# A change to a kernel

A Trainium2 kernel in raw Bass. Each change is traced through the code before it is run; then its result is given, and at the end why.

## The inputs

From the reference program:

~~~python
kernel_name = 'mk_lm_tower_d2_tok_ids256_r4_13b78b'
~~~

The reference program's inputs, by name, type and shape:

~~~text
x: int32 [16, 512]
L0_tok_W: float32 [64, 4360]
L0_attn_Wq: float32 [64, 64]
L0_attn_Wk: float32 [64, 64]
L0_attn_Wv: float32 [64, 64]
L0_ffn_Wr: float32 [64, 8]
L0_ffn_br: float32 [8]
L0_ffn_W1: float32 [8, 64, 128]
L0_ffn_b1: float32 [8, 128]
L0_ffn_W2: float32 [8, 128, 64]
L0_ffn_b2: float32 [8, 64]
L0_ffn_gamma: float32 [64]
L0_ffn_beta: float32 [64]
L1_attn_w_qkv: float32 [64, 768]
L1_attn_b_qkv: float32 [768]
L1_attn_w_proj: float32 [256, 64]
L1_attn_b_proj: float32 [64]
L1_attn_scale: float32 [1, 8, 1, 1]
L1_attn_mem_k: float32 [8, 4, 32]
L1_attn_mem_v: float32 [8, 4, 32]
L1_ffn_route_id: int32 [64]
L1_ffn_Wi: float32 [128, 64]
L1_ffn_bi: float32 [128]
L1_ffn_Wr: float32 [2, 16, 128, 128]
L1_ffn_br: float32 [2, 16, 128]
L1_ffn_Ws: float32 [2, 1, 128, 128]
L1_ffn_bs: float32 [2, 1, 128]
L1_ffn_Wo: float32 [64, 128]
L1_ffn_bo: float32 [64]
~~~

## The kernel

This version passes the check below. Parts that the changes do not touch are left out, as marked.

~~~python
from contextlib import ExitStack, contextmanager
import concourse.bass as bass
from concourse import mybir
F32 = mybir.dt.float32
I32 = mybir.dt.int32
U32 = mybir.dt.uint32
ALU = mybir.AluOpType
ACT = mybir.ActivationFunctionType
AX = mybir.AxisListType
P = 128
B, S, D = 16, 512, 64
T = S // P
# ... lines 13 to 19 left out
R, HID = 16, 128
# ... lines 21 to 27 left out
PAIRS = B // 2
# ... lines 29 to 81 left out
def setup(nc, a, t):
    with phase(nc) as (ctx, take):
# ... lines 84 to 91 left out
        sem = lambda name: take(nc.alloc_semaphore(name))
        loaded, cleared, made = sem("loaded"), sem("cleared"), sem("made")
# ... lines 94 to 121 left out
        def _(sp):
            sp.dma_start(t["token_ids"][:, :], a["token_ids"]).then_inc(ids_loaded, 16)
            for dst, src in loads[0::2]:
                sp.dma_start(dst, src).then_inc(loaded, 16)
            sp.wait_ge(loaded, 16 * len(loads))
        @block.gpsimd
        def _(pool):
            nc.gpsimd.memset(t["ident"][:, :], 0.0).then_inc(cleared, 1)
            nc.gpsimd.memset(t["ones_row"][:, :], 1.0)
            nc.gpsimd.memset(t["minus_half"][:, :], -0.5)
            pool.wait_ge(cleared, 1)
            nc.gpsimd.affine_select(out=t["ident"][:, :], in_=t["ident"][:, :], compare_op=ALU.not_equal,
                                    fill=1.0, base=0, pattern=[[-1, P]], channel_multiplier=1).then_inc(made, 1)
            pool.wait_ge(made, 1)
# ... lines 136 to 160 left out
        def _(dve):
# ... lines 162 to 171 left out
            dve.wait_ge(made, 1)
# ... lines 173 to 176 left out
def attention0(nc, a, t):
    with phase(nc) as (ctx, take):
# ... lines 179 to 182 left out
        def sem(name):
            return [take(nc.alloc_semaphore(f"a_{name}{u}")) for u in range(2)]
# ... lines 185 to 192 left out
        xT, mixT = sb("xT", [P, S]), sb("mixT", [P, S])
# ... lines 194 to 199 left out
        cleared = take(nc.alloc_semaphore("a_cleared"))
# ... lines 201 to 203 left out
        xT_ps, xT_sb, mix_ps, mix_sb = sem("xT_ps"), sem("xT_sb"), sem("mix_ps"), sem("mix_sb")
# ... lines 205 to 207 left out
        x2T_ps, x2T_saved = sem("x2T_ps"), sem("x2T_saved")
        oT_ps, oT_sb = sem("oT_ps"), sem("oT_sb")
        chain = take(nc.alloc_semaphore("a_chain"))
# ... lines 211 to 213 left out
        def _(pool):
# ... lines 215 to 222 left out
                    nc.gpsimd.indirect_dma_start(
                        out=gathered_rows[u][:, j, :], out_offset=None, in_=a["table"],
                        in_offset=bass.IndirectOffsetOnAxis(ap=ids[u][:, j:j + 1].bitcast(U32), axis=0),
                    ).then_inc(gathered[u], 16)
            def reciprocal_root(k, u, ready, done, number):
                pool.wait_ge(ready[u], number)
                nc.gpsimd.tensor_tensor(rstd[k][u][:, :], var_eps[k][u][:, :], t["minus_half"][:, :], ALU.pow) \
                    .then_inc(done[u], 1)
            def turn(i, ahead, front):
                if front:
                    for u in range(2):
                        reciprocal_root(0, u, var1, rstd1, i + 2)
                if ahead:
                    gather(i + 2, 0)
                for u in range(2):
                    reciprocal_root(1, u, var2, rstd2, i + 1)
                    pool.wait_ge(h_added[u], i + 2)
                    pool.sem_inc(gate["pool"], 1)
                    nc.gpsimd.tensor_copy(t["hidden"][:, bass.ds(i * (2 * T) + u * T, T), :], h[u][:, :, :]) \
                        .then_inc(h_saved[u], 1)
                for u in range(2):
                    pool.wait_ge(x2_ready[u], i + 1)
                    pool.sem_inc(gate["pool"], 1)
                    nc.gpsimd.tensor_copy(t["normed"][:, bass.ds(i * (2 * T) + u * T, T), :], x2[u][:, :, :]) \
                        .then_inc(x2_saved[u], 1)
                if ahead:
                    gather(i + 2, 1)
            for u in range(2):
                pool.sem_inc(h_saved[u], 1)
                pool.sem_inc(x2_saved[u], 1)
                pool.sem_inc(ids_ready[u], 1)
            for u in range(2):
                reciprocal_root(0, u, var1, rstd1, 1)
            for u in range(2):
                gather(1, u)
            with pool.Fori(0, PAIRS - 2) as i:
                turn(i, True, True)
            turn(PAIRS - 2, False, True)
            turn(PAIRS - 1, False, False)
        @block.vector
        def _(dve):
            count = [0]
            def link(ins):
                count[0] += 1
                ins.then_inc(chain, 1)
                dve.wait_ge(chain, count[0])
            def variance(k, u, x):
                for j in range(T):
                    last = nc.vector.bn_stats(stats[k][u][:, j, :], x[u][:, j, :])
                link(last)
                for j in range(T):
                    last = nc.vector.bn_aggr(mean_var[k][u][:, j, :], stats[k][u][:, j, :])
                link(last)
                return nc.vector.tensor_scalar(var_eps[k][u][:, :], mean_var[k][u][:, :, 1], EPS, None, ALU.add)
            def normalise(k, dst, x, u):
                for j in range(T):
                    last = nc.vector.tensor_scalar(dst[u][:, j, :], x[u][:, j, :], mean_var[k][u][:, j, 0:1],
                                                   rstd[k][u][:, j:j + 1], ALU.subtract, ALU.mult)
                return last
            def front(i, u, first=False):
                if not first:
                    dve.wait_ge(gathered[u], i * (16 * T))
                    dve.sem_inc(gate["dve"], 1)
                dve.wait_ge(embedded_saved[u], i + 1)
                dve.sem_inc(gate["dve"], 1)
                nc.vector.tensor_tensor(embedded[u][:, :, :], gathered_rows[u][:, :, :],
                                        spread(not_pad[:, bass.ds(i * (2 * T) + u * T, T)], D), ALU.mult) \
                    .then_inc(rows_used[u], 1)
                dve.wait_ge(rows_used[u], i + 2)
                dve.sem_inc(gate["dve"], 1)
                variance(0, u, embedded).then_inc(var1[u], 1)
            def norm1(i, u):
                dve.wait_ge(rstd1[u], i + 1)
                normalise(0, xn, embedded, u).then_inc(xn_ready[u], 1)
            def turn(i, ahead):
                for k in range(T):
                    for u in range(2):
                        dve.wait_ge(score_ps[u], i * T + k + 1)
                        nc.vector.tensor_reduce(neg_max[u][:, k:k + 1], ps_sc[u][k % 2][:, :], AX.X, ALU.max,
                                                negate=True).then_inc(max_ready[u], 1)
# ... lines 303 to 317 stand in the diff
                    dve.wait_ge(embedded_saved[u], i + 2)
                    dve.sem_inc(gate["dve"], 1)
                    dve.wait_ge(o_ps[u], i + 1)
                    dve.sem_inc(gate["dve"], 1)
                    nc.vector.tensor_tensor(h[u][:, :, :], ps_vo[u][:, 0:T * D].rearrange("p (k d) -> p k d", k=T),
                                            t["hidden"][:, bass.ds(i * (2 * T) + u * T, T), :], ALU.add).then_inc(h_added[u], 1)
                    dve.wait_ge(h_added[u], i + 2)
                    dve.sem_inc(gate["dve"], 1)
                    variance(1, u, h).then_inc(var2[u], 1)
                for u in range(2):
                    dve.wait_ge(rstd2[u], i + 1)
                    dve.sem_inc(gate["dve"], 1)
                    dve.wait_ge(x2_saved[u], i + 1)
                    normalise(1, x2, h, u).then_inc(x2_ready[u], 1)
                dve.sem_clear(chain)
                count[0] = 0
# ... lines 334 to 345 stand in the diff
            count[0] = 0
            with dve.Fori(0, PAIRS - 1) as i:
                turn(i, True)
            turn(PAIRS - 1, False)
        @block.tensor
        def _(pe):
            def to_features(u, x):
# ... lines 353 to 361 stand in the diff
                    pe.wait_ge(xT_sb[u], i + 1)
# ... lines 363 to 374 stand in the diff
                            pe.wait_ge(mix_sb[u], i + 1)
                        if k >= 2:
# ... lines 377 to 384 stand in the diff
                        last = nc.tensor.matmul(ps_x[u][:, :], values[u][:, k, :], weights[u][:, k, :],
                                                start=(k == 0), stop=(k == T - 1))
                    last.then_inc(oT_ps[u], 1)
                for u in range(2):
                    pe.wait_ge(oT_sb[u], i + 1)
                    pe.sem_inc(gate["pe"], 1)
                    for j in range(T):
# ... lines 392 to 412 stand in the diff
                for u in range(2):
                    act.wait_ge(xT_ps[u], i + 1)
                    nc.scalar.activation(xT[u][0:D, :], ps_x[u][:, :], ACT.Copy).then_inc(xT_sb[u], 1)
                for u in range(2):
                    act.wait_ge(mix_ps[u], i + 1)
                    nc.scalar.activation(mixT[u][0:D, :], ps_x[u][:, :], ACT.Copy).then_inc(mix_sb[u], 1)
            def save_embedded(i, u):
                act.wait_ge(var1[u], i + 1)
                act.sem_inc(gate["act"], 1)
                nc.scalar.activation(t["hidden"][:, bass.ds(i * (2 * T) + u * T, T), :], embedded[u][:, :, :], ACT.Copy) \
                    .then_inc(embedded_saved[u], 1)
            def weigh(i, ahead):
                for k in range(T):
                    for u in range(2):
                        act.wait_ge(max_ready[u], i * T + k + 1)
                        nc.scalar.activation(weights[u][:, k, :], ps_sc[u][k % 2][:, :], ACT.Exp,
                                             bias=neg_max[u][:, k:k + 1], accum_out=weight_sum[u][:, k:k + 1]) \
                            .then_inc(exp_ready[u], 1)
# ... lines 431 to 436 stand in the diff
            def tail(i):
                for u in range(2):
                    act.wait_ge(x2T_ps[u], i + 1)
                    act.sem_inc(gate["act"], 1)
                    nc.scalar.activation(t["normedT"][0:D, bass.ds(i * (2 * S) + u * S, S)], ps_x[u][:, :], ACT.Copy,
                                         accum_out=t["token_sums"][:, bass.ds(i * 2 + u, 1)]) \
                        .then_inc(x2T_saved[u], 1)
            for u in range(2):
                act.sem_inc(x2T_saved[u], 1)
                act.sem_inc(embedded_saved[u], 1)
            act.wait_ge(cleared, 2)
            for u in range(2):
                save_embedded(0, u)
# ... lines 450 to 456 stand in the diff
def router(nc, t):
    with phase(nc) as (ctx, take):
        def sb(name, shape, dt=F32):
            return ctx.enter_context(nc.sbuf_tensor("r_" + name, shape, dt))
        means = sb("means", [D, B])
        load_rows = sb("load_rows", [B, B])
        top, neg_top, total, inv = sb("top", [B, 1]), sb("neg_top", [B, 1]), sb("total", [B, 1]), sb("inv", [B, 1])
        probs, shrink = sb("probs", [B, E0]), sb("shrink", [B, E0])
        best, best_at = sb("best", [B, 8]), sb("best_at", [B, 8], U32)
        pair = sb("pair", [B, 2])
        gate_row = sb("gate_row", [1, 2 * B])
        ps_logits = ctx.enter_context(nc.psum_tensor("r_logits", [B, E0], F32))
        ps_loads = ctx.enter_context(nc.psum_tensor("r_loads", [B, E0], F32))
        ps_gates = ctx.enter_context(nc.psum_tensor("r_gates", [P, 2 * B], F32))
        sem = lambda name: take(nc.alloc_semaphore("r_" + name))
        means_ready, logits_ps, steps, exps = sem("means_ready"), sem("logits_ps"), sem("steps"), sem("exps")
        probs_ready, loads_ps, pair_ready, rows_in = sem("probs_ready"), sem("loads_ps"), sem("pair_ready"), sem("rows_in")
        max_ready, gates_ps = sem("max_ready"), sem("gates_ps")
        block = ctx.enter_context(nc.Block())
        @block.tensor
        def _(pe):
            pe.wait_ge(means_ready, 1)
            nc.tensor.matmul(ps_logits[:, :], means[:, :], t["w_route"][:, :], start=True, stop=False)
            nc.tensor.matmul(ps_logits[:, :], t["ones_row"][:, 0:B], t["b_route"][:, :], start=False, stop=True) \
                .then_inc(logits_ps, 1)
            pe.wait_ge(probs_ready, 1)
            nc.tensor.matmul(ps_loads[:, :], load_rows[:, :], probs[:, :], start=True, stop=True).then_inc(loads_ps, 1)
            pe.wait_ge(rows_in, 32)
            nc.tensor.matmul(ps_gates[:, :], t["ones_row"][:, :], gate_row[:, :], start=True, stop=True) \
                .then_inc(gates_ps, 1)
        @block.scalar
        def _(act):
            act.wait_ge(max_ready, 1)
            nc.scalar.activation(probs[:, :], ps_logits[:, :], ACT.Exp, bias=neg_top[:, :], accum_out=total[:, :]) \
                .then_inc(exps, 1)
            act.wait_ge(max_ready, 2)
            nc.scalar.activation(probs[:, :], shrink[:, :], ACT.Exp, bias=neg_top[:, :], accum_out=total[:, :]) \
                .then_inc(exps, 1)
            act.wait_ge(max_ready, 3)
            nc.scalar.activation(pair[:, :], best[:, 0:2], ACT.Exp, bias=neg_top[:, :], accum_out=total[:, :]) \
                .then_inc(exps, 1)
            act.wait_ge(gates_ps, 1)
            nc.scalar.activation(t["gate_cols"][:, :], ps_gates[:, :], ACT.Copy).then_inc(exps, 1)
            act.wait_ge(exps, 4)
        @block.vector
        def _(dve):
            count = [0]
            def link(ins):
                count[0] += 1
                ins.then_inc(steps, 1)
                dve.wait_ge(steps, count[0])
            nc.vector.memset(load_rows[:, :], float(S))
            nc.vector.tensor_scalar(means[:, :], t["token_sums"][:, :], 1.0 / S, None, ALU.mult).then_inc(means_ready, 1)
            dve.wait_ge(logits_ps, 1)
            nc.vector.tensor_reduce(neg_top[:, :], ps_logits[:, :], AX.X, ALU.max, negate=True).then_inc(max_ready, 1)
            dve.wait_ge(exps, 1)
            link(nc.vector.reciprocal(inv[:, :], total[:, :]))
            nc.vector.tensor_scalar(probs[:, :], probs[:, :], inv[:, :], None, ALU.mult).then_inc(probs_ready, 1)
            dve.wait_ge(probs_ready, 1)
            dve.wait_ge(loads_ps, 1)
            link(nc.vector.reciprocal(shrink[:, :], ps_loads[:, :]))
            link(nc.vector.tensor_scalar(shrink[:, :], shrink[:, :], CAPACITY, 1.0, ALU.mult, ALU.min))
            link(nc.vector.tensor_tensor(shrink[:, :], shrink[:, :], probs[:, :], ALU.mult))
            nc.vector.tensor_reduce(neg_top[:, :], shrink[:, :], AX.X, ALU.max, negate=True).then_inc(max_ready, 1)
            dve.wait_ge(exps, 2)
            link(nc.vector.reciprocal(inv[:, :], total[:, :]))
            link(nc.vector.tensor_scalar(probs[:, :], probs[:, :], inv[:, :], None, ALU.mult))
            link(nc.vector.max(best[:, :], probs[:, :]))
            link(nc.vector.max_index(best_at[:, :], best[:, :], probs[:, :]))
            nc.vector.tensor_scalar(neg_top[:, :], best[:, 0:1], -1.0, None, ALU.mult).then_inc(max_ready, 1)
            dve.wait_ge(exps, 3)
            link(nc.vector.reciprocal(inv[:, :], total[:, :]))
            nc.vector.tensor_scalar(pair[:, :], pair[:, :], inv[:, :], None, ALU.mult).then_inc(pair_ready, 1)
        @block.sync
        def _(sp):
            sp.wait_ge(pair_ready, 1)
            sp.dma_start(gate_row[:, :].rearrange("a (b k) -> a b k", k=2), pair[:, :]).then_inc(rows_in, 16)
            sp.dma_start(t["expert_row"][:, :].rearrange("a (b k) -> a b k", k=2), best_at[:, 0:2]).then_inc(rows_in, 16)
            sp.wait_ge(rows_in, 32)
def experts(nc, a, t):
    with phase(nc) as (ctx, take):
# ... lines 538 to 542 left out
        def sem(name):
            return take(nc.alloc_semaphore("e_" + name))
# ... lines 545 to 557 left out
        cleared = sem("cleared")
# ... lines 559 to 570 left out
        def _(sp):
            with sp.Fori(0, PAIRS // 2) as i:
                for v in range(2):
                    sp.wait_ge(y_ps, i * 2 + v + 1)
                    for c in range(4):
                        e = sp.value_load(t["expert_row"][0:1, bass.ds(i * 8 + 4 * v + c, 1)], min_val=0, max_val=E0 - 1)
                        sp.dma_start(w1[v][0:D, c, :], a["L0_ffn_W1"][bass.ds(e, 1), :, :].rearrange("e d f -> (e d) f")) \
                            .then_inc(w_loaded[v], 16)
                        sp.dma_start(w2[v][:, c, :], a["w2_b1"][bass.ds(e, 1), :, :].rearrange("e f d -> (e f) d")) \
                            .then_inc(w_loaded[v], 16)
                        sp.dma_start(b2[v][:, c:c + 1], a["b2"][bass.ds(e, 1), :, :].rearrange("e d o -> (e d) o")).then_inc(w_loaded[v], 16)
        @block.tensor
        def _(pe):
            def front(n, v, times):
                pe.wait_ge(w_loaded[v], times * LOADED)
                pe.sem_inc(gate["pe"], 1)
                for c in range(4):
                    nc.tensor.matmul(ps_h[c][:, :], w1[v][:, c, :], t["normedT"][:, bass.ds(n * (2 * S) + c // 2 * S, S)],
                                     start=True, stop=True).then_inc(h_ps, 1)
                pe.wait_ge(w2_gated, n + 1)
                for u in range(2):
                    pe.wait_ge(gelu_ready, n * 2 + u + 1)
                    for k in range(2):
                        last = nc.tensor.matmul(ps_h[2 * u][0:D, :], w2g[:, 2 * u + k, :], act_h[:, 2 * u + k, :],
                                                start=(k == 0), stop=(k == 1))
                    last.then_inc(yT_ps, 1)
                pe.wait_ge(r_ready, n + 1)
                for u in range(2):
                    pe.wait_ge(yT_sb, n * 2 + u + 1)
                    pe.sem_inc(gate["pe"], 1)
                    for j in range(T):
                        last = nc.tensor.transpose(ps_y[:, u * T + j, :], yT[u][:, j * P:(j + 1) * P],
                                                   t["ident"][0:D, 0:D])
                last.then_inc(y_ps, 1)
            def tail(n):
                for u in range(2):
                    pe.wait_ge(x3_ready, n * 2 + u + 1)
                    pe.sem_inc(gate["pe"], 1)
                    pe.wait_ge(x3T_saved, n * 2 + u + 1)
                    pe.sem_inc(gate["pe"], 1)
                    for j in range(T):
                        last = nc.tensor.transpose(ps_x[u][:, j * P:(j + 1) * P], x3[:, u * T + j, :], t["ident"][:, :])
                    last.then_inc(x3T_ps, 1)
            pe.wait_ge(cleared, 2)
            pe.sem_inc(y_ps, 2)
            pe.sem_inc(x3T_ps, 1)
            front(0, 0, 1)
            with pe.Fori(0, PAIRS // 2 - 1) as i:
                front(i * 2 + 1, 1, i + 1)
                tail(i * 2)
                front(i * 2 + 2, 0, i + 2)
                tail(i * 2 + 1)
            front(PAIRS - 1, 1, PAIRS // 2)
            tail(PAIRS - 2)
            tail(PAIRS - 1)
        @block.scalar
        def _(act):
            def front(n, v):
                for u in range(2):
                    for k in range(2):
                        act.wait_ge(h_ps, n * 4 + 2 * u + k + 1)
                        last = nc.scalar.activation(act_h[:, 2 * u + k, :], ps_h[2 * u + k][:, :], ACT.Gelu,
                                                    bias=w2[v][:, 2 * u + k, D:D + 1])
                    last.then_inc(gelu_ready, 1)
                for u in range(2):
                    act.wait_ge(yT_ps, n * 2 + u + 1)
                    nc.scalar.activation(yT[u][:, :], ps_h[2 * u][0:D, :], ACT.Identity, bias=bias[:, u:u + 1]) \
                        .then_inc(yT_sb, 1)
            def tail(n):
                for u in range(2):
                    act.wait_ge(x3T_ps, n * 2 + u + 2)
                    act.sem_inc(gate["act"], 1)
                    nc.scalar.activation(t["normedT"][0:D, bass.ds(n * (2 * S) + u * S, S)], ps_x[u][:, :], ACT.Copy) \
                        .then_inc(x3T_saved, 1)
            act.sem_inc(x3T_saved, 2)
            front(0, 0)
            with act.Fori(0, PAIRS // 2 - 1) as i:
                front(i * 2 + 1, 1)
                tail(i * 2)
                front(i * 2 + 2, 0)
                tail(i * 2 + 1)
            front(PAIRS - 1, 1)
            tail(PAIRS - 2)
            tail(PAIRS - 1)
        @block.vector
        def _(dve):
# ... lines 657 to 704 left out
                dve.wait_ge(h_ready, n + 1)
                dve.sem_inc(gate["dve"], 1)
                variance(h)
                dve.wait_ge(x3T_ps, n * 2 + 1)
                dve.sem_inc(gate["dve"], 1)
                normalise(x3, h, n * 4 + 2, x3_ready)
                dve.sem_clear(chain)
                count[0] = 0
            for v in range(2):
                nc.vector.memset(w1[v][D:P, :, :], 0.0).then_inc(cleared, 1)
            dve.sem_inc(r_ready, 1)
            gates(0, 0, 1)
            dve.wait_ge(chain, 1)
            dve.sem_clear(chain)
            count[0] = 0
            with dve.Fori(0, PAIRS // 2 - 1) as i:
                turn(i * 2, 1, i + 1)
                turn(i * 2 + 1, 0, i + 2)
            turn(PAIRS - 2, 1, PAIRS // 2)
            turn(PAIRS - 1)
        @block.gpsimd
        def _(pool):
            def reciprocal_roots(before):
                for u in range(2):
                    tiles = slice(u * T, (u + 1) * T)
                    pool.wait_ge(var_ready, before + u + 1)
                    nc.gpsimd.tensor_tensor(rstd[:, tiles], var_eps[:, tiles], t["minus_half"][:, :], ALU.pow) \
                        .then_inc(rstd_ready, 1)
            pool.sem_inc(h_saved, 1)
            with pool.Fori(0, PAIRS) as n:
                hidden = t["hidden"][:, bass.ds(n * TILES, TILES), :]
                nc.gpsimd.tensor_tensor(hidden_beta[:, :, :], hidden, t["beta"][:, :, :], ALU.add).then_inc(beta_added, 1)
                reciprocal_roots(n * 4)
                reciprocal_roots(n * 4 + 2)
                pool.wait_ge(h_ready, n + 1)
                pool.sem_inc(gate["pool"], 1)
                nc.gpsimd.tensor_copy(hidden, h[:, :, :]).then_inc(h_saved, 1)
def attention1(nc, t):
    with phase(nc) as (ctx, take):
        def sb(name, shape, dt=F32):
            return ctx.enter_context(nc.sbuf_tensor("c_" + name, shape, dt))
        def sb2(name, shape, dt=F32):
            return [sb(f"{name}{u}", shape, dt) for u in range(2)]
        def ps(name, width):
            return ctx.enter_context(nc.psum_tensor("c_" + name, [P, width], F32))
        def sem(name):
            return take(nc.alloc_semaphore("c_" + name))
        w_qk = sb2("w_qk", [D + 1, 2 * HD])
        w_vm = sb("w_vm", [D + 1, 2, VM])
        x_in = sb2("x_in", [D + 1, S])
        qT, kT = sb2("qT", [P, S]), sb2("kT", [P, S])
        vals = sb2("vals", [P, T + 1, HV])
        scores = sb2("scores", [P, T, SK])
        left = sb2("left", [P, SK])
        largest = sb("largest", [P, T, TOPK])
        shift = sb("shift", [P, T, 2])
        factors = sb("factors", [P, 2])
        masked = sb2("masked", [P, SK])
        expT = sb2("expT", [P, T + 1, P])
        oT = sb("oT", [HV, S])
        ps_s = [ps(f"ps_s{k}", S) for k in range(2)]
        ps_t = [ps(f"ps_t{k}", 2 * S) for k in range(2)]
        ps_o = ps("ps_o", S)
        ps_v = ps("ps_v", S)
        def vm(u, lo, hi):
            return ps_v[:, OW:OW + T * 2 * VM].rearrange("p (j w) -> p j w", j=T)[:, :, u * VM + lo:u * VM + hi]
        cleared, made = sem("cleared"), sem("made")
        staged = [sem(f"staged{u}") for u in range(2)]
        mem_staged = [sem(f"mem_staged{u}") for u in range(2)]
        s_ps, s_copied, v_ps, v_copied = sem("s_ps"), sem("s_copied"), sem("v_ps"), sem("v_copied")
        values_ps, memory_copied = sem("values_ps"), sem("memory_copied")
        s_ready, found, shifts, dropped = sem("s_ready"), sem("found"), sem("shifts"), sem("dropped")
        subtracted, exps, expT_ps, expT_copied = sem("subtracted"), sem("exps"), sem("expT_ps"), sem("expT_copied")
        pv_done, o_copied = sem("pv_done"), sem("o_copied")
        chain = sem("chain")
        gate = {e: sem(f"gate_{e}") for e in ("pool", "act", "dve", "pe")}
        in_loop = NH - 4
        block = ctx.enter_context(nc.Block())
        STAGED = (48, 32)
        RING = T + 1
        O_CREDIT, S_CREDIT = 2 * T, 2 * RING
        @block.sync
        def _(sp):
            sp.wait_ge(made, 1)
            with sp.Fori(0, B) as b:
                with sp.Fori(0, H // 2) as g:
                    for u in range(2):
                        sp.wait_ge(s_copied, (b * H + g * 2) * RING + (u + 1) * RING)
                        sp.dma_start(w_qk[u][:, :], t["w_qk"][:, bass.ds(g * 2 + u, 1), :].rearrange("p h c -> p (h c)")) \
                            .then_inc(staged[u], 16)
                        sp.dma_start(x_in[u][0:D, :], t["normedT"][0:D, bass.ds(b * S, S)]).then_inc(staged[u], 16)
                        if u == 0:
                            sp.dma_start(w_vm[:, :, :], t["w_vm"][:, bass.ds(g * 2, 2), :]).then_inc(staged[u], 16)
                        sp.wait_ge(pv_done, (b * H + g * 2) * T + (u + 1) * T)
                        sp.dma_start(vals[u][0:M, T, 0:HD],
                                     t["mem_v"][:, bass.ds(g * 2 + u, 1), :].rearrange("p h c -> p (h c)")) \
                            .then_inc(mem_staged[u], 16)
        @block.tensor
        def _(pe):
            def project(n, u, turns):
                pe.wait_ge(staged[u], turns * STAGED[u])
                pe.wait_ge(s_copied, n * RING - 1 + S_CREDIT)
                nc.tensor.matmul(ps_s[u][0:2 * HD, :], w_qk[u][:, :], x_in[u][:, :], start=True, stop=True) \
                    .then_inc(s_ps, 1)
            def project_values():
                for j in range(T):
                    last = nc.tensor.matmul(ps_v[:, OW + j * 2 * VM:OW + (j + 1) * 2 * VM], x_in[0][:, j * P:(j + 1) * P],
                                            w_vm[:, :, :].rearrange("p h c -> p (h c)"), start=True, stop=True)
                last.then_inc(values_ps, 1)
            def score(n, u, j):
                pe.wait_ge(s_copied, n * RING + max(j, 1) + S_CREDIT)
                nc.tensor.matmul(ps_s[(u + j + 1) % 2][:, :], qT[u][:, j * P:(j + 1) * P], kT[u][:, :],
                                 start=True, stop=True).then_inc(s_ps, 1)
            def turn_over(n, j):
                pe.wait_ge(exps, n * T + j + 1)
                for c in range(T):
                    nc.tensor.transpose(ps_t[j % 2][:, c * P:(c + 1) * P], masked[j % 2][:, c * P:(c + 1) * P],
                                        t["ident"][:, :])
                nc.tensor.transpose(ps_t[j % 2][0:M, S:S + P], masked[j % 2][:, S:SK], t["ident"][:, :]) \
                    .then_inc(expT_ps, 1)
            def apply(n, u, j, turns=None):
                pe.wait_ge(expT_copied, n * T + j + 1)
                if j == 0:
                    pe.wait_ge(v_copied, n + 1)
                    pe.wait_ge(mem_staged[u], turns * 16)
                for c in range(T + 1):
                    last = nc.tensor.matmul(ps_o[0:HV, j * P:(j + 1) * P], vals[u][:, c, :], expT[j % 2][:, c, :],
                                            start=(c == 0), stop=(c == T))
                last.then_inc(pv_done, 1)
            def queries_first(n):
                pe.wait_ge(o_copied, n + 1)
                pe.sem_inc(gate["pe"], 1)
                for j in range(T):
                    last = nc.tensor.transpose(ps_v[:, j * HV:(j + 1) * HV], oT[:, j * P:(j + 1) * P],
                                               t["ident"][0:HV, 0:HV])
                return last
            def head(n, u, turns, turns_ahead=None, first=False, last=False):
                if not last:
                    score(n + 1, 1 - u, 0)
                if not first:
                    apply(n - 1, 1 - u, T - 1)
                if not last:
                    score(n + 1, 1 - u, 1)
                pe.wait_ge(v_copied, n + 1)
                if not last:
                    pe.wait_ge(memory_copied, n + 2)
                if not first:
                    queries_first(n - 1).then_inc(v_ps, 1)
                else:
                    pe.sem_inc(v_ps, 1)
                turn_over(n, 0)
                for j in range(1, T):
                    if not last and j + 1 < T:
                        score(n + 1, 1 - u, j + 1)
                    if turns_ahead is not None and j + 1 == T:
                        project(n + 2, u, turns_ahead)
                        if u == 0:
                            pe.wait_ge(v_copied, n + 2)
                            project_values()
                    apply(n, u, j - 1, turns)
                    turn_over(n, j)
            pe.wait_ge(made, 1)
            pe.sem_inc(pv_done, O_CREDIT)
            project(0, 0, 1)
            project_values()
            pe.sem_inc(v_ps, 1)
            for j in range(T):
                score(0, 0, j)
            project(1, 1, 1)
            head(0, 0, 1, 2, first=True)
# ... lines 875 to 883 left out
        def _(act):
# ... lines 885 to 917 left out
            def head(n, u, pairs=None, first=False, ahead=True, last=False):
                if not first:
# ... lines 920 to 925 left out
                if not first:
                    copy_outputs(n - 1)
                exponent(n, 0)
                copy_values(n + 1, 1 - u, outputs=not first, values=not last)
# ... lines 930 to 935 left out
                if ahead:
                    copy_qk(n + 2, u)
            act.wait_ge(made, 1)
# ... lines 939 to 945 left out
            head(0, 0, 1, first=True)
# ... lines 947 to 950 left out
            head(NH - 2, 0, NH // 2, ahead=False)
            head(NH - 1, 1, ahead=False, last=True)
# ... lines 953 to 987 left out
        def _(dve):
# ... lines 989 to 1011 left out
            def head(n, u, first=False):
                for k in range(T // 2 * PASSES):
# ... lines 1014 to 1017 left out
                    elif not first:
# ... lines 1019 to 1023 left out
            for u in range(2):
# ... lines 1025 to 1028 left out
                nc.vector.memset(ps_t[u][:, S:S + P], 0.0).then_inc(cleared, 1)
            dve.wait_ge(cleared, 2)
# ... lines 1031 to 1033 left out
            last.then_inc(made, 1)
            dve.wait_ge(made, 1)
            head(0, 0, first=True)
# ... lines 1037 to 1046 left out
def routed_ffn(nc, a, t, out):
    with phase(nc) as (ctx, take):
# ... lines 1049 to 1053 left out
        def sem(name):
            return take(nc.alloc_semaphore("d_" + name))
# ... lines 1056 to 1062 left out
        xT = [sb(f"xT{u}", [P, S]) for u in range(2)]
# ... lines 1064 to 1075 left out
        cleared, chain = sem("cleared"), sem("chain")
# ... lines 1077 to 1080 left out
        def _(sp):
            def load(n, v):
                for j in range(TILES):
                    route = sp.value_load(t["route_row"][0:1, bass.ds(n * TILES + j, 1)], min_val=0, max_val=R - 1)
                    sp.dma_start(w_routed[v][:, j, :, :].rearrange("p l c -> p (l c)"),
                                 a["w_routed"][bass.ds(route, 1), :, :].rearrange("r p c -> (r p) c")) \
                        .then_inc(w_loaded[v], 16)
            def store(n):
                sp.wait_ge(result_ready, n + 2)
                sp.dma_start(out[bass.ds(n * 2, 2), :, :].rearrange("b (j p) d -> p (b j) d", p=P),
# ... lines 1091 to 1093 left out
            sp.sem_inc(stored, 16)
            with sp.Fori(0, PAIRS // 2 - 1) as i:
# ... lines 1096 to 1098 left out
            store(PAIRS - 2)
            store(PAIRS - 1)
            sp.wait_ge(stored, 16 * (PAIRS + 1))
        @block.gpsimd
        def _(pool):
# ... lines 1104 to 1109 left out
            def front(n):
                for u in range(2):
                    tiles = slice(u * T, (u + 1) * T)
                    pool.wait_ge(var_ready, n * 2 + u + 1)
                    nc.gpsimd.tensor_tensor(rstd[:, tiles], var_eps[:, tiles], t["minus_half"][:, :], ALU.pow) \
                        .then_inc(rstd_ready, 1)
                pool.wait_ge(h_added, n + 1)
                pool.sem_inc(gate["pool"], 1)
                nc.gpsimd.tensor_copy(t["hidden"][:, bass.ds(n * TILES, TILES), :], h[:, :, :]).then_inc(h_saved, 1)
            pool.sem_inc(h_saved, 1)
            front(0)
            add_shared(0, 1)
            with pool.Fori(0, PAIRS // 2 - 1) as i:
                front(i * 2 + 1)
                add_shared(1, i + 1)
                front(i * 2 + 2)
                add_shared(0, i + 2)
            front(PAIRS - 1)
            add_shared(1, PAIRS // 2)
        @block.vector
        def _(dve):
# ... lines 1131 to 1135 left out
            def attend(n):
                ours = t["heads"][:, bass.ds(n * (2 * H * OW), 2 * H * OW)].rearrange("p (h j c) -> p h j c", h=2 * H, j=T)
                link(nc.vector.reciprocal(inv[:, :, :], ours[:, :, :, HD]))
                for u in range(2):
                    heads = slice(u * H, (u + 1) * H)
                    for j in range(T):
                        last = nc.vector.tensor_tensor(attended[:, u * T + j, :].rearrange("p (h c) -> p h c", h=H),
                                                       ours[:, heads, j, 0:HD], spread(inv[:, heads, j], HD), ALU.mult)
                    last.then_inc(attended_ready, 1)
# ... lines 1145 to 1182 left out
            for u in range(2):
                nc.vector.memset(xT[u][D:P, :], 0.0).then_inc(cleared, 1)
            dve.sem_inc(result_ready, 1)
            attend(0)
# ... lines 1187 to 1190 left out
            with dve.Fori(0, PAIRS - 1) as n:
                attend(n + 1)
# ... lines 1193 to 1195 left out
            finish(PAIRS - 1)
        @block.tensor
        def _(pe):
# ... lines 1199 to 1230 left out
            def first(n):
                for u in range(2):
                    pe.wait_ge(xT_sb, n * 2 + u + 1)
                    nc.tensor.matmul(ps_g[u][:, :], t["w_inT"][:, :], xT[u][:, :], start=True, stop=True) \
# ... lines 1235 to 1256 left out
            def turn(n, v, ahead=True):
                first(n)
                if ahead:
# ... lines 1260 to 1262 left out
                if ahead:
# ... lines 1264 to 1266 left out
                if ahead:
                    to_features(n + 1)
            pe.wait_ge(cleared, 2)
# ... lines 1270 to 1273 left out
            with pe.Fori(0, PAIRS // 2 - 1) as i:
                turn(i * 2, 0)
                turn(i * 2 + 1, 1)
            turn(PAIRS - 2, 0)
            turn(PAIRS - 1, 1, ahead=False)
        @block.scalar
        def _(act):
# ... lines 1281 to 1295 left out
            def copy_xT(n):
                for u in range(2):
                    act.wait_ge(xT_ps, n * 2 + u + 1)
                    nc.scalar.activation(xT[u][0:D, :], ps_a[u][0:D, 0:S], ACT.Copy).then_inc(xT_sb, 1)
            def first(n):
# ... lines 1301 to 1310 left out
            def turn(n, v, ahead=True):
                first(n)
                if ahead:
# ... lines 1314 to 1318 left out
                if ahead:
# ... lines 1320 to 1323 left out
            with act.Fori(0, PAIRS // 2 - 1) as i:
                turn(i * 2, 0)
                turn(i * 2 + 1, 1)
            turn(PAIRS - 2, 0)
            turn(PAIRS - 1, 1, ahead=False)
# ... lines 1329 to 1376 left out
~~~

## The check

Each version is built for the chip and then run in the instruction-level simulator with its race detector on. The run must end, and the outputs must be finite and agree with the reference within bounds. A version can fail by a data race, a semaphore race, a deadlock, NaN or inf, wrong values, a read of memory that it has not written, or a refusal by the build. The simulator fills memory that was never written with NaN and refuses most reads of bytes that still belong to an earlier tile.

## Change 1, to the kernel above

~~~diff
--- before.py
+++ after.py
@@ -303,15 +303,14 @@
                     if ahead and k in (1, 2):
                         front(i + 1, k - 1)
                 for u in range(2):
+                    if ahead:
+                        norm1(i + 1, u)
                     dve.wait_ge(exp_ready[u], i * T + T)
                     link(nc.vector.reciprocal(inv_sum[u][:, :], weight_sum[u][:, :]))
                     dve.wait_ge(v_ps[u], i + 1)
                     nc.vector.tensor_tensor(values[u][:, :, :],
                                             ps_vo[u][:, 0:T * D].rearrange("p (k d) -> p k d", k=T),
                                             spread(inv_sum[u][:, :], D), ALU.mult).then_inc(v_ready[u], 1)
-                for u in range(2):
-                    if ahead:
-                        norm1(i + 1, u)
                 for u in range(2):
                     dve.wait_ge(h_saved[u], i + 1)
                     dve.sem_inc(gate["dve"], 1)
@@ -334,12 +333,12 @@
             for u in range(2):
                 dve.sem_inc(h_added[u], 1)
                 dve.sem_inc(rows_used[u], 1)
-                nc.vector.memset(xT[u][:, :], 0.0)
-                nc.vector.memset(mixT[u][:, :], 0.0).then_inc(cleared, 1)
-            dve.wait_ge(cleared, 2)
             link(nc.vector.tensor_scalar(not_pad[:, :], t["token_ids"][:, :], 0.0, None, ALU.not_equal))
             for u in range(2):
                 front(0, u, first=True)
+                nc.vector.memset(xT[u][D:P, :], 0.0)
+                nc.vector.memset(mixT[u][D:P, :], 0.0).then_inc(cleared, 1)
+            dve.wait_ge(cleared, 2)
             for u in range(2):
                 norm1(0, u)
             dve.sem_clear(chain)
@@ -353,9 +352,11 @@
                 for j in range(T):
                     last = nc.tensor.transpose(ps_x[u][:, j * P:(j + 1) * P], x[u][:, j, :], t["ident"][:, :])
                 return last
-            def front(i):
+            def features(i, first=False):
                 for u in range(2):
                     pe.wait_ge(xn_ready[u], i + 1)
+                    if not first:
+                        pe.wait_ge(x2T_saved[u], i)
                     pe.sem_inc(gate["pe"], 1)
                     to_features(u, xn).then_inc(xT_ps[u], 1)
                 for u in range(2):
@@ -363,12 +364,14 @@
                     pe.sem_inc(gate["pe"], 1)
                     nc.tensor.matmul(ps_x[u][:, :], t["mix_qk"][:, :], xT[u][:, :], start=True, stop=True) \
                         .then_inc(mix_ps[u], 1)
+            def make_values(i):
+                for u in range(2):
                     pe.wait_ge(h_added[u], i + 1)
                     for k in range(T):
                         last = nc.tensor.matmul(ps_vo[u][:, k * D:(k + 1) * D], xT[u][:, k * P:(k + 1) * P],
                                                 t["wv0T"][:, :], start=True, stop=True)
                     last.then_inc(v_ps[u], 1)
-            def attend(i):
+            def score(i):
                 for k in range(T):
                     for u in range(2):
                         if k == 0:
@@ -377,8 +380,12 @@
                             pe.wait_ge(exp_ready[u], i * T + k - 1)
                         nc.tensor.matmul(ps_sc[u][k % 2][:, :], xT[u][:, k * P:(k + 1) * P], mixT[u][:, :],
                                          start=True, stop=True).then_inc(score_ps[u], 1)
-                for u in range(2):
-                    pe.wait_ge(x2T_saved[u], i + 1)
+            def weigh(i, last=False):
+                for u in range(2):
+                    if last:
+                        pe.wait_ge(x2T_saved[u], i + 1)
+                    else:
+                        pe.wait_ge(mix_sb[u], i + 2)
                     pe.wait_ge(v_ready[u], i + 1)
                     pe.sem_inc(gate["pe"], 1)
                     for k in range(T):
@@ -392,21 +399,23 @@
                         last = nc.tensor.transpose(ps_vo[u][:, j * D:(j + 1) * D], oT[u][:, j * P:(j + 1) * P],
                                                    t["ident"][0:D, 0:D])
                     last.then_inc(o_ps[u], 1)
-            def tail(i, last=False):
+            def tail(i):
                 for u in range(2):
                     pe.wait_ge(x2_ready[u], i + 1)
-                    if not last:
-                        pe.wait_ge(mix_sb[u], i + 2)
                     pe.sem_inc(gate["pe"], 1)
                     to_features(u, x2).then_inc(x2T_ps[u], 1)
             pe.wait_ge(cleared, 2)
-            front(0)
+            features(0, first=True)
+            make_values(0)
             with pe.Fori(0, PAIRS - 1) as i:
-                attend(i)
-                front(i + 1)
+                score(i)
+                features(i + 1)
+                weigh(i)
+                make_values(i + 1)
                 tail(i)
-            attend(PAIRS - 1)
-            tail(PAIRS - 1, last=True)
+            score(PAIRS - 1)
+            weigh(PAIRS - 1, last=True)
+            tail(PAIRS - 1)
         @block.scalar
         def _(act):
             def front(i):
@@ -431,6 +440,7 @@
                 if ahead:
                     for u in range(2):
                         save_embedded(i + 1, u)
+                    front(i + 1)
                 for u in range(2):
                     act.wait_ge(oT_ps[u], i + 1)
                     nc.scalar.activation(oT[u][:, :], ps_x[u][:, :], ACT.Copy).then_inc(oT_sb[u], 1)
@@ -450,7 +460,6 @@
             front(0)
             with act.Fori(0, PAIRS - 1) as i:
                 weigh(i, True)
-                front(i + 1)
                 tail(i)
             weigh(PAIRS - 1, False)
             tail(PAIRS - 1)
~~~

### Trace

1. The diff, hunk by hunk, all in `attention0`.
 - DVE `turn`: `norm1(i + 1, u)` moves into the values loop, before that u's `exp_ready` wait. Touches `xn`, `rstd1`, `xn_ready`.
 - DVE prologue: memsets shrink to `xT[u][D:P, :]` and `mixT[u][D:P, :]` and move behind `front(0, u, first=True)`. Touches `cleared`.
 - PE `front` is split into `features` (new wait `x2T_saved[u] >= i`) and `make_values`. Touches `ps_x`, `ps_vo`, `xT`.
 - PE `attend` is split into `score` and `weigh(i, last=False)`. `weigh` waits on `x2T_saved` or on `mix_sb[u], i + 2`.
 - PE `tail` loses its `mix_sb` wait and its `last` parameter. The trip is now score(i), features(i+1), weigh(i), make_values(i+1), tail(i).
 - ACT: `front(i + 1)` moves into `weigh`, before the `oT` copies.

2. DVE prologue. Could ACT and DVE wait on each other? ACT runs `act.sem_inc(embedded_saved[u], 1)` before `act.wait_ge(cleared, 2)`, so DVE's `front(0, u)` meets `embedded_saved[u] >= 1`, the memsets follow, and `cleared` reaches 2. `not_pad` is still written under `link` before `front` reads it. No cycle.

3. Rows 0:D of `xT` and `mixT` are no longer zeroed. ACT writes `xT[u][0:D, :]` and `mixT[u][0:D, :]` over all columns. PE reads `xT` in the mix matmul after `xT_sb[u] >= i + 1`, and `make_values` follows that wait on the same queue. `score` waits for `mix_sb` at its k == 0 branch. Partitions 64..127 come from the memsets, and PE waits for `cleared` 2. No unwritten byte is read.

4. `norm1(i+1, u)` earlier. It waits for `rstd1[u] >= i + 2`, which Pool makes from `var1[u] >= i + 2`; DVE's `front(i+1, k-1)` supplies that at k = 1, 2, before this loop. At trip 0, Pool's `turn(0)` begins with that root and is held by nothing later on DVE. For `xn[u]`, the earlier reader is `features(i)`. DVE has waited for pair i's `score_ps[u]`, whose matmuls follow those transposes, and the Trainium skill's TensorE page says matmuls complete in program order. Ordered.

5. `features(i+1)` overwriting `ps_x`. The wait is `x2T_saved[u] >= i + 1`. ACT pre-increments by 1 and each `tail` adds 1, so trip 0 needs 1 (already there), trip 3 needs 4 (tails 0..2) and trip 6 needs 7 (tails 0..5). In trip 0 the last ACT reader of `ps_x[u]` is the mix copy of pair 0, and `score(0)` waits for `mix_sb[u] >= 1`. The `xT` overwrite by ACT comes after `xT_ps`, raised behind `score(i)` and `make_values(i)`. Both buffers hold.

6. Deadlock of the new order. ACT in trip i: exps, `save_embedded(i+1)`, `front(i+1)`, oT copies, `tail(i)`. PE: score(i), transposes and mix of i+1, oT matmuls, o transposes, values of i+1, x2 transposes. ACT's `xT_ps >= i + 2` needs `xn_ready >= i + 2`; DVE gives u=0 at once, and u=1 after `exp_ready[0]` and `v_ps[0] >= i + 1`, both raised without `front(i+1)`. `make_values(i+1)` waits for `h_added >= i + 2`, which follows `o_ps` of weigh(i), issued earlier. The engines agree on the order, so no cycle.

7. `weigh(i)` writing `ps_x`. The chain on `ps_x[u]` in a trip is xT(i+1), mix(i+1), oT(i), x2T(i). ACT reads mix(i+1) with `nc.scalar.activation(mixT[u][0:D, :], ps_x[u][:, :], ACT.Copy).then_inc(mix_sb[u], 1)`. The oT matmul must therefore wait for `mix_sb[u] >= i + 2`. The code chooses its wait per u:
 `if last: pe.wait_ge(x2T_saved[u], i + 1)` / `else: pe.wait_ge(mix_sb[u], i + 2)`.
 In the same u loop stands `last = nc.tensor.matmul(ps_x[u][:, :], values[u][:, k, :], weights[u][:, k, :], ...)`, then `last.then_inc(oT_ps[u], 1)`. Which `last` does u = 1 test?

8. By hand, trip 0, `weigh(0)`. At u=0 `last` is False, and PE waits for `mix_sb[0] >= 2` and `v_ready[0] >= 1`. Four matmuls rebind `last` to an instruction object. At u=1 that object is true as an ordinary Python object, so the emitted wait is `x2T_saved[1] >= 1`. The pre-increment has already met it, and `features(1)` has already waited for it. The wait for `mix_sb[1] >= 2` is never emitted. Trip 3 is alike: `x2T_saved[1] >= 4`, already awaited in `features(4)`. The body is traced once under `Fori`, so all seven trips carry it.

9. Does another edge order ACT's read of `ps_x[1]` before PE's write? `mix_sb[0] >= 2` covers only ACT's u=0 copy; the u=1 copy comes next on ACT. `v_ready[1]` comes from DVE, which needs `rstd1[1]`, `exp_ready[1] >= T` and `v_ps[1]`; the exps precede `front(i+1)` on ACT, so they say nothing of the mix copy. `oT_sb` is awaited only in the second loop, after the write. `mix_ps[1]` orders PE to ACT, the wrong way. No edge exists.

10. Timing makes the overlap likely. `v_ready[1]` needs only a reciprocal and a multiply after `xn_ready[1]`, while ACT's mix copy for u=1 comes behind the u=1 transposes, two xT copies, the mix matmul and the u=0 copy. PE passes soon after `mix_sb[0]` and needs four matmuls for u=0 before writing `ps_x[1]` with `start=True`, while ACT may still be reading that bank. The Trainium skill's PSUM page says TensorE writing a bank and quadrant while ScalarE reads it is a collision, and that the hardware does not stall.

11. The old place of that wait was `tail`, whose u loop calls `to_features` and binds no local `last`; there the flag kept its value. The new `tail(i)` relies on weigh's `oT_sb[u]` waits, which cover both u.

12. Remaining places. The final `weigh(PAIRS - 1, last=True)` waits for `x2T_saved >= 8`: 1 plus seven tails, right for both u. `ps_sc` reuse by `score(i+1)` at k = 0, 1 is covered by `v_ready`, which follows `exp_ready >= i * T + T` on DVE. `values`, `weights` and `oT` are overwritten only after `v_ps`, `max_ready` and `oT_ps` of the next pair, all behind weigh(i) on PE. `make_values(i+1)` on `ps_vo` is covered by `h_added`.

13. Weighing. One fault, present in every loop trip: PE's oT matmul into `ps_x[1]` is unordered with ACT's copy of the mix result from it, because `last` is rebound inside the loop that tests it. Wrong `mixT[1]` values would be a consequence, but the race detector meets the unordered pair first. Nothing found stops the build or hangs the engines. The forecast is a data race on `ps_x[1]` in the first trip.

Verdict before the run: it fails with a data race (chance of passing: 4 in 100).

### Result

The version failed with a data race.

~~~text
PsumBankConflict: PSUM bank conflict (core 0): Activation READ(a_ps_x1) and the earlier PE WRITE(a_ps_x1) both use PSUM bank 1, partitions 0-31, and nothing orders them: the earlier instruction is PE instruction #53 and engine Activation is only synchronized with PE instructions through #45.
Prior Instruction I-767 :  PE Matmult out=[dt.float32@a_ps_x1_set:[[512, 64], [1, 512]]] in=[dt.float32@heads_set+3584:[[16896, 128], [1, 512]], dt.float32@a_values1_set+192:[[256, 128], [1, 64]]] start_tensor_calc=False stop_tensor_calc=True tile_size=(128, 64) tile_position=(0, 0)  update:S[a_oT_ps1]++1
Current Instruction I-941 : ACT Activation wait:S[a_mix_ps1]>=R[Activation_tmp_908] out=[dt.float32@a_mixT1_set:[[512, 64], [1, 512]]] in=[dt.float32@a_ps_x1_set:[[512, 64], [1, 512]], 0, 1, 0] func=ActivationFunctionType.Copy  update:S[a_mix_sb1]++1
~~~

## Trying a fix

Step 8 found this fault, and step 9 found no other edge. Prior I-767 is the oT matmul of `weigh` for u = 1, raising `a_oT_ps1`; current I-941 is ACT's mix copy from `a_ps_x1`. ACT knows PE only through #45, before #53. The flag needs a name that the matmul loop never rebinds.

~~~diff
--- before.py
+++ after.py
@@ -381,7 +381,7 @@
                         nc.tensor.matmul(ps_sc[u][k % 2][:, :], xT[u][:, k * P:(k + 1) * P], mixT[u][:, :],
                                          start=True, stop=True).then_inc(score_ps[u], 1)
-            def weigh(i, last=False):
-                for u in range(2):
-                    if last:
+            def weigh(i, final=False):
+                for u in range(2):
+                    if final:
                         pe.wait_ge(x2T_saved[u], i + 1)
                     else:
@@ -415,5 +415,5 @@
                 tail(i)
             score(PAIRS - 1)
-            weigh(PAIRS - 1, last=True)
+            weigh(PAIRS - 1, final=True)
             tail(PAIRS - 1)
         @block.scalar
~~~

Both u now emit `mix_sb[u] >= i + 2` in every loop trip, so each oT matmul follows ACT's mix copy. ACT issues `front(i + 1)` before it waits for `oT_ps`, so the added wait closes no cycle. The last pair keeps `x2T_saved[u] >= 8`, from 1 plus seven tails. The remaining risk is a fault hidden by the first abort, perhaps on a left-out line; the traced buffers and counts hold. Chance of passing: 88 in 100.

The patched version passed the check.

The pass confirms that both u now get the `mix_sb` wait and that the new trip order runs to its end in the simulator; the patched version was not run on a chip. The rename cures the fault and adds only the order that was missing for u=1. It gives up no part of the change, only the overlap of the u=1 oT matmul with ACT's copy, which was the race. No printed line shows another place to mend.

## Why change 1 failed

The deciding rule is Python name binding, in the code: a name assigned in a loop keeps its new value in the next iteration. Before the change, `tail` held the `mix_sb` wait and bound no `last` of its own; the oT matmul ran ahead of the next pair's mix matmul.

A chip could be harmed: the mix result can be overwritten unread, and the Trainium skill's PSUM page says overlapping accesses collide without a stall (not run).

The trace in hindsight. The forecast was right, and steps 7 to 9 decided it. Recounted: `x2T_saved` needs 1, 4 and 7 at trips 0, 3 and 6 and has exactly those; the final 8 is 1 plus seven tails. Step 10 judged timing by guess and allowed a read still in progress; in the run the write came before the copy. "First trip" in step 13 fits: at one instruction per matmul or transpose, a second trip would add 50 to the PE count (8 scores, 10 in `features`, 16 in `weigh`, 8 values and 8 in `tail`). Apart from the renamed flag, the patched version keeps the lines that steps 3 to 6 and 12 judge, so its pass bears out, for the simulator, that the new order has no cycle and that the buffers are reused in order.

To carry over. When a builder function's flag chooses a wait inside an unrolled Python loop, check whether the loop body assigns that name: the first iteration may get one wait and the later ones another.
